# A change to a kernel

A Trainium2 kernel in raw Bass. Each change is traced through the code before it is run; then its result is given, and at the end why.

## The inputs

The reference program's inputs, by name, type and shape:

~~~text
x: float32 [128, 128, 384]
adj: float32 [128, 128, 128]
L0_gnn_Wl: float32 [2, 384, 384]
L0_gnn_bl: float32 [2, 384]
L0_gnn_Ws: float32 [2, 384, 384]
L0_gnn_bs: float32 [2, 384]
L0_gnn_Wr: float32 [2, 384, 384]
L0_gnn_br: float32 [2, 384]
L0_gnn_ln_w: float32 [2, 384]
L0_gnn_ln_b: float32 [2, 384]
L0_ffn_enc_w: float32 [384, 64]
L0_ffn_enc_b: float32 [64]
L0_ffn_sw_w: float32 [64, 8]
L0_ffn_sw_b: float32 [8]
L0_ffn_w1: float32 [8, 384, 64]
L0_ffn_b1: float32 [8, 64]
L0_ffn_w2: float32 [8, 64, 384]
L0_ffn_b2: float32 [8, 384]
~~~

## The kernel

This version passes the check below. Parts that the changes do not touch are left out, as marked.

~~~python
from contextlib import ExitStack
import numpy as np
import concourse.bass as bass
from concourse import mybir
F32 = mybir.dt.float32
F32R = mybir.dt.float32r
I32 = mybir.dt.int32
U32 = mybir.dt.uint32
ALU = mybir.AluOpType
ACT = mybir.ActivationFunctionType
AX_X = mybir.AxisListType.X
P = 128
# ... lines 13 to 18 left out
def build(nc, x, adj, Wl, bl, Ws, bs, Wr, br, ln_w, ln_b,
          enc_w, enc_b, sw_w, sw_b, w1, b1, w2, b2, out):
    B, S, D = x.shape
    L = Wl.shape[0]
    C = D // P
    E, _, R = w1.shape
    TOKENS = B * S
    T = 2
    TILE = T * P
    TILES = TOKENS // TILE + E
    CAP = TOKENS + TILE
    TAIL = E * CAP
    WORDS = D + 4
    SCALE, SHIFT, PROB, ID = D, D + 1, D + 2, D + 3
    BATCH = 4
    RING = 8
# ... lines 35 to 38 left out
    with ctx:
        def sb(name, shape, dt=F32, where=ctx):
            return where.enter_context(nc.sbuf_tensor(name, shape, dt))
        def sem(name):
            return ctx.enter_context(nc.semaphore(name))
        def per_layer(name):
            return [sem(f"{name}{l}") for l in range(L)]
        buckets = nc.dram_tensor("buckets", [TAIL + TILE, WORDS], F32, kind="Internal").ap()
        bank = [ctx.enter_context(nc.psum_tensor(f"bank{k}", [P, 512], F32)) for k in range(8)]
        ident = sb("ident", [P, P])
# ... lines 49 to 57 left out
        wt_in = [sem(f"wt_in{l}") for l in range(L)]
# ... lines 59 to 65 stand in the diff
            "w2_cleared", "w2_high_made", "w2_spare_made", "w2_low_made"))
        scattered = [sem(f"scattered{k}") for k in range(RING)]
# ... lines 68 to 70 left out
        gnn_ctx = ExitStack()
        with gnn_ctx:
# ... lines 73 to 76 left out
            beta = sb("beta", [P, L, D], F32, gnn_ctx)
            def ring_sb(n, name, shape, dt=F32):
                return [sb(f"{name}{k}", shape, dt, gnn_ctx) for k in range(n)]
# ... lines 80 to 86 stand in the diff
            h1 = ring_sb(2, "h1_", [P, D])
            hT = sb("hT", [P, D], F32, gnn_ctx)
            hT_hi = ring_sb(2, "hT_hi", [P, D], F32R)
# ... lines 90 to 98 left out
            ln1_scale = sb("ln1_scale", [P, 1], F32, gnn_ctx)
            ln1_shift = sb("ln1_shift", [P, 1], F32, gnn_ctx)
            row_max, neg_max, exp_sum, sum_all, denom, denom_sq, var_e, out_scale = (
# ... lines 102 to 105 left out
            mv = ring_sb(2, "mv", [P, 2])
# ... lines 107 to 119 stand in the diff
            swb_all = sb("swb_all", [P, E], F32, gnn_ctx)
            ones = sb("ones", [P, P], F32, gnn_ctx)
            earlier = sb("earlier", [P, P], F32, gnn_ctx)
            minus_half = sb("minus_half", [P, 1], F32, gnn_ctx)
            route_w = sb("route_w", [P, C, E], F32, gnn_ctx)
            route_nb = sb("route_nb", [P, E], F32, gnn_ctx)
            rank = sb("rank", [P, E], F32, gnn_ctx)
            ids = sb("ids", [P, BATCH], F32, gnn_ctx)
            below, odds, key_of, placed = (sb(n, [P, BATCH, E], F32, gnn_ctx) for n in (
                "below", "odds", "key_of", "placed"))
            neg_logits = sb("neg_logits", [P, BATCH, E], F32, gnn_ctx)
            lowest, odds_sum, best, dest = (sb(n, [P, BATCH], F32, gnn_ctx) for n in (
                "lowest", "odds_sum", "best", "dest"))
            dest_words = sb("dest_words", [P, RING], I32, gnn_ctx)
# ... lines 134 to 144 left out
            x_loaded = [sem(f"x_loaded{k}") for k in range(2)]
# ... lines 146 to 152 stand in the diff
            carried, first_added, second_added, third_added, counts_ready = map(sem, (
                "carried", "first_added", "second_added", "third_added", "counts_ready"))
            places_done, placed_done, dest_done, ids_done, ids_moved, dest_ready = map(sem, (
                "places_done", "placed_done", "dest_done", "ids_done", "ids_moved", "dest_ready"))
            table = sem("table")
# ... lines 158 to 164 stand in the diff
            delta_ready, deltaT_done, deltaThi_ready, deltaTlo_ready = map(sem, (
                "delta_ready", "deltaT_done", "deltaThi_ready", "deltaTlo_ready"))
            sum_done, denom_done, denomsq_done = map(sem, ("sum_done", "denom_done", "denomsq_done"))
# ... lines 168 to 172 left out
            bn_done, stats_done, eps_added, scale_ready, centred, tail_done, relu_done = map(sem, (
                "bn_done", "stats_done", "eps_added", "scale_ready", "centred", "tail_done", "relu_done"))
            x1_ready = sem("x1_ready")
            hT_bank, turned_bank, score_bank = bank[0], bank[1], bank[7]
            left_bank, right_bank, self_bank = bank[2], bank[3], bank[4]
# ... lines 178 to 184 stand in the diff
            route_parts = setup_bank[:, C * P:C * P + (C + 1) * E]
            weight_banks = (bank[4], bank[5], bank[6])
            LAG = 2
# ... lines 188 to 194 stand in the diff
                return s + B if isinstance(s, int) and s + LAG >= B else s * 2 + (LAG + 1)
            def known(s, l, key):
                return None if isinstance(s, int) and not 0 <= s < B else (s, l, key)
# ... lines 198 to 210 left out
            def slots(i, key):
                for half in range(2):
                    u, w, v = around(i, key, half)
                    if u or (isinstance(i, int) and i == B + LAG and half == 0):
                        yield half, u, w, v, second(i, key, half) if u else None
                    else:
                        yield half, None, None, None, None
            def number(u, half):
                n = place(u[0], u[1])
                return n, n % 2 if isinstance(n, int) else half
            def later(n):
                return not isinstance(n, int) or n > 0
            def steps(eng, step):
                for i in range(0, FIRST):
                    step(i, i)
# ... lines 226 to 251 stand in the diff
                            sp.wait_ge(masks_ready, s)
                        sp.dma_start(adj_in[:], adj[s, :, :]).then_inc(adj_loaded, 16)
# ... lines 254 to 257 left out
                    def step(i, key):
                        if known(i + 3, 0, key + 3):
                            load_x(i + 3, (key + 3) % 2)
                        if known(i + 1, 0, key + 1):
                            load_adj(i + 1)
                        if known(i - LAG, 1, key):
                            load_residual(i - LAG)
# ... lines 265 to 305 left out
                @block.tensor
# ... lines 307 to 313 stand in the diff
                        for c in range(C):
                            last = pe.transpose(hT_bank[:, c * P:(c + 1) * P], rows[:, c * P:(c + 1) * P], ident[:])
                        last.then_inc(hT_done, 1)
# ... lines 317 to 351 left out
                    def aggregate(n, k):
# ... lines 353 to 364 left out
                        pe.wait_ge(deltaTlo_ready, n + 1)
# ... lines 366 to 394 stand in the diff
                        score_bank_free(n, u)
                        pe.wait_ge(counts_ready, s + 1)
                        pe.wait_ge(one_hot_ready, s + 1)
                        if after(s, 1):
                            pe.wait_ge(placed_done, s + 1 - BATCH)
                        side = counts[k // BATCH]
                        pe.matmul(places_of, earlier[:], one_hot[:].rearrange("p t e -> p (t e)"), start=True, stop=False)
                        pe.matmul(places_of, ones[:], side[:, 0:BATCH, :].rearrange("p t e -> p (t e)"),
                                  start=False, stop=True).then_inc(places_done, BATCH)
# ... lines 404 to 425 left out
                    def open_banks():
# ... lines 427 to 429 left out
                        for b in (left_bank, right_bank, self_bank, *ctx_banks):
                            last = pe.matmul(b[:, 0:D], ident_r[:], wT_hi[:, 0, 0, 0, :], start=True, stop=True)
                        last.then_inc(opened, 1)
                    def step(i, key):
                        for half, u, _, v, t in slots(i, key):
                            n = passed(i)
                            if u:
                                n, odd = number(u, half)
                                project_self(u, n, odd)
                                project_left(u, n, odd)
# ... lines 440 to 458 stand in the diff
                                aggregate(n, odd)
                            if u and isinstance(i, int) and i == 0:
# ... lines 461 to 475 left out
                def _(act):
# ... lines 477 to 490 left out
                    def seed_self(u, n):
                        if later(n):
                            act.wait_ge(selfterm_ready, n)
                        act.copy(self_bank[:, 0:D], bias_rep[1][:, u[1], :]).then_inc(selfseed_ready, 1)
# ... lines 495 to 500 stand in the diff
                        act.wait_ge(ln1_scale_ready, s + 1)
# ... lines 502 to 508 stand in the diff
                            act.wait_ge(ctx_done, n)
                        act.copy(left_hi[:], left_bank[:, 0:D]).then_inc(lefthi_ready, 1)
                    def high_right(n):
                        act.wait_ge(right_done, n + 1)
                        act.copy(right_hi[:], right_bank[:, 0:D]).then_inc(righthi_ready, 1)
                    def high_deltaT(n):
                        act.wait_ge(deltaT_done, n + 1)
# ... lines 516 to 554 stand in the diff
                            act.wait_ge(odds_sum_done, s + 1 - BATCH)
                        act.activation(odds[:].rearrange("p t e -> p (t e)"), below[:].rearrange("p t e -> p (t e)"),
                                       ACT.Exp, scale=-1.0).then_inc(odds_ready, BATCH)
# ... lines 558 to 570 left out
                    def high_weights(l):
                        for m in range(3):
                            for dc in range(C):
                                n = (l * 3 + m) * C + dc
# ... lines 575 to 584 stand in the diff
                                seed_left(u, n)
# ... lines 586 to 609 stand in the diff
                    act.dma_start(enc_in[:], enc_w.rearrange("(c p) r -> p c r", p=P)).then_inc(const_in, 16)
                    act.dma_start(sw_in[:], sw_w).then_inc(const_in, 16)
# ... lines 612 to 632 stand in the diff
                        dve.wait_ge(x_loaded[k], 8 * (s - k) + 16)
                        if later(s):
# ... lines 635 to 678 left out
                    def centre(w, n, odd):
                        dve.wait_ge(stats_done, n + 1)
                        o = ctx_banks[odd][:, 0:D]
                        dve.scalar_tensor_tensor(o, o, mv[odd][:, 0:1], gamma[:, w[1], :],
                                                 ALU.subtract, ALU.mult).then_inc(centred, 1)
# ... lines 684 to 691 stand in the diff
                        dve.tensor_tensor(left_lo[:], left_bank[:, 0:D], left_hi[:].bitcast(F32), ALU.subtract
                                          ).then_inc(leftlo_ready, 1)
# ... lines 694 to 709 left out
                    def x1_stats(s, k):
# ... lines 711 to 713 left out
                        dve.bn_stats(x1_bn[:], rows[:, k, 0:D]).then_inc(x1_bn_done, 1)
                        dve.wait_ge(x1_bn_done, s + 1)
                        if later(s):
# ... lines 717 to 727 stand in the diff
                        dve.wait_ge(neg_ready, s + 1)
                        dve.tensor_reduce(lowest[:], neg_logits[:], AX_X, ALU.min).then_inc(lowest_done, BATCH)
                        dve.wait_ge(lowest_done, s + 1)
                        if after(s, 1):
                            dve.wait_ge(odds_ready, s + 1 - BATCH)
# ... lines 733 to 739 stand in the diff
# ... lines 740 to 742 left out
                        dve.scalar_tensor_tensor(key_of[:], below[:], 0.0,
                                                 rank[:].unsqueeze(1).broadcast_to([P, BATCH, E]),
# ... lines 745 to 750 stand in the diff
# ... lines 751 to 755 left out
                    def read_places(s):
                        dve.wait_ge(places_done, s + 1)
                        if after(s, 1):
# ... lines 759 to 776 stand in the diff
# ... lines 777 to 824 left out
                    def constants():
# ... lines 826 to 828 left out
                        for e in range(E):
# ... lines 830 to 835 stand in the diff
                        dve.tensor_scalar(route_w[:], by_chunk, -1.0, None, ALU.mult).then_inc(route_w_made, 1)
                        dve.tensor_tensor(route_nb[:], route_parts[:, C * E:(C + 1) * E], swb_all[:], ALU.add
                                          ).then_inc(route_w_made, 1)
                        dve.wait_ge(route_w_made, 2)
# ... lines 840 to 848 stand in the diff
                            if u:
                                n, odd = number(u, half)
                                masked_sums(u, n, odd)
                            if w:
                                ctx_stats(*number(w, 1 - half))
                            if u:
# ... lines 855 to 889 stand in the diff
# ... lines 890 to 897 left out
                    def first_steps(i, key):
                        step(i, key)
                        if isinstance(i, int) and i == 0:
                            dve.wait_ge(filled, 1)
# ... lines 902 to 907 stand in the diff
                @block.gpsimd
                def _(pool):
# ... lines 910 to 915 left out
                    def residual(s, k):
                        pool.wait_ge(relu_done, s + 1)
# ... lines 918 to 924 stand in the diff
                            pool.wait_ge(x1_rstd_done, s)
                        pool.nop(nofuse=True)
                        pool.tensor_scalar(x1_t[:], x1_mv[:, 1:2], LN_INPUT_EPS, None, ALU.add).then_inc(x1_eps_added, 1)
# ... lines 928 to 934 left out
                    def count(s, k):
# ... lines 936 to 951 left out
                        pool.tensor_tensor(now[:, 3:5, :], now[:, 3:5, :], one_hot[:, 0:2, :], ALU.add
                                           ).then_inc(third_added, BATCH)
# ... lines 954 to 968 stand in the diff
                            pool.wait_ge(delta_ready, place(s - MASKS, 1) + 1)
# ... lines 970 to 995 left out
# ... lines 996 to 1002 stand in the diff
# ... lines 1003 to 1009 left out
                    def step(i, key):
                        for half, u, w, _, t in slots(i, key):
                            if half == 0 and isinstance(i, int) and i < LAG:
                                x_scale(i + 2)
                            if w:
                                layer_scale(*number(w, 1 - half))
# ... lines 1016 to 1039 stand in the diff
                    pool.nop(nofuse=True)
# ... lines 1041 to 1165 left out
                    def step(i, k):
                        if there(i - 1):
                            turn(i - 1, k - 1)
                        if there(i - 2):
                            hidden(i - 2, k - 2)
                        if there(i - 3):
                            output(i - 3, k - 3)
# ... lines 1173 to 1211 left out
                    def step(i, k):
                        if there(i):
                            normalise(i, k)
                        if there(i - 1):
                            pick_w1(i - 1, k - 1)
                            high(i - 1, k - 1)
                        if there(i - 2):
                            gelu(i - 2, k - 2)
# ... lines 1220 to 1252 left out
                    def step(i, k):
                        if there(i):
                            normalise(i, k)
                        if there(i - 1):
                            low(i - 1, k - 1)
                        if there(i - 2):
                            gelu_high(i - 2, k - 2)
                        if there(i - 3):
                            combine(i - 3, (k - 3) % RING)
# ... lines 1262 to 1286 left out
                    def step(i, k):
                        if there(i - 2):
                            gelu_low(i - 2, k - 2)
                        if there(i - 3):
                            store(i - 3, (k - 3) % RING)
# ... lines 1292 to 1315 left out
~~~

## The check

Each version is built for the chip and then run in the instruction-level simulator with its race detector on. The run must end, and the outputs must be finite and agree with the reference within bounds. A version can fail by a data race, a semaphore race, a deadlock, NaN or inf, wrong values, a read of memory that it has not written, or a refusal by the build. The simulator fills memory that was never written with NaN and refuses most reads of bytes that still belong to an earlier tile.

## Change 1, to the kernel above

~~~diff
--- before.py
+++ after.py
@@ -59,7 +59,8 @@
         zeroed, ident_made, ident_r_made = sem("zeroed"), sem("ident_made"), sem("ident_r_made")
         filled, route_consts_made = sem("filled"), sem("route_consts_made")
         wT_done, wT_hi_made, wT_lo_made = sem("wT_done"), sem("wT_hi_made"), sem("wT_lo_made")
-        encT_done, encT_made, encb_made = sem("encT_done"), sem("encT_made"), sem("encb_made")
+        encT_done, enc_summed, enc_mean_made = sem("encT_done"), sem("enc_summed"), sem("enc_mean_made")
+        encT_made, encb_made = sem("encT_made"), sem("encb_made")
         route_done, route_w_made, route_made = sem("route_done"), sem("route_w_made"), sem("route_made")
         w1_high_made, w1_low_made = sem("w1_high_made"), sem("w1_low_made")
         w2_cleared, w2_high_made, w2_spare_made, w2_low_made = map(sem, (
@@ -80,7 +81,7 @@
             stage = sb("stage", [P, 3, L, C, D], F32, gnn_ctx)
             x_in = ring_sb(2, "x_in", [P, D])
             x_res = sb("x_res", [P, D], F32, gnn_ctx)
-            relu_out = sb("relu_out", [P, D], F32, gnn_ctx)
+            tail_out = sb("tail_out", [P, D], F32, gnn_ctx)
             adj_in = sb("adj_in", [P, P], F32, gnn_ctx)
             masks = ring_sb(MASKS, "masks", [P, 3, P])
             h0 = sb("h0_", [P, D], F32, gnn_ctx)
@@ -107,13 +108,14 @@
             rows = sb("rows", [P, RING, WORDS], F32, gnn_ctx)
             row_words = rows[:].bitcast(I32)
             pads = sb("pads", [P, T, WORDS], F32, gnn_ctx)
-            n2 = sb("n2", [P, D], F32, gnn_ctx)
-            n2T = sb("n2T", [P, D], F32, gnn_ctx)
+            x1T = sb("x1T", [P, D], F32, gnn_ctx)
             x1_bn = sb("x1_bn", [P, 6], F32, gnn_ctx)
             x1_mv = sb("x1_mv", [P, 2], F32, gnn_ctx)
             x1_t = sb("x1_t", [P, 1], F32, gnn_ctx)
             enc_in = sb("enc_in", [P, C, R], F32, gnn_ctx)
             encT = sb("encT", [R, C, P], F32, gnn_ctx)
+            enc_sum = sb("enc_sum", [R, 1], F32, gnn_ctx)
+            enc_mean = sb("enc_mean", [R, 1], F32, gnn_ctx)
             sw_in = sb("sw_in", [R, E], F32, gnn_ctx)
             encb_col = sb("encb_col", [R, 1], F32, gnn_ctx)
             encb_wide = sb("encb_wide", [R, P], F32, gnn_ctx)
@@ -146,7 +148,7 @@
             xres_loaded, adj_loaded = map(sem, ("xres_loaded", "adj_loaded"))
             x1_bn_done, x1_stats_done, x1_eps_added, x1_rstd_done, x1_scale_ready = map(sem, (
                 "x1_bn_done", "x1_stats_done", "x1_eps_added", "x1_rstd_done", "x1_scale_ready"))
-            n2_ready, n2T_done, n2T_ready, logits_done = map(sem, ("n2_ready", "n2T_done", "n2T_ready", "logits_done"))
+            x1T_done, x1T_ready, logits_done, logits_read = map(sem, ("x1T_done", "x1T_ready", "logits_done", "logits_read"))
             neg_ready, lowest_done, below_ready, odds_ready, odds_sum_done, prob_ready = map(sem, (
                 "neg_ready", "lowest_done", "below_ready", "odds_ready", "odds_sum_done", "prob_ready"))
             key_done, best_done, one_hot_ready = map(sem, ("key_done", "best_done", "one_hot_ready"))
@@ -158,7 +160,7 @@
             bias_loaded = sem("bias_loaded")
             ln1_bn_done, ln1_stats_done = sem("ln1_bn_done"), sem("ln1_stats_done")
             ln1_eps_added, ln1_rstd_done, ln1_scale_ready = sem("ln1_eps_added"), sem("ln1_rstd_done"), sem("ln1_scale_ready")
-            h_ready = per_layer("h_ready")
+            h0_ready = sem("h0_ready")
             masks_ready = sem("masks_ready")
             hT_done, hT_ready, hThi_ready, hTlo_ready = map(sem, ("hT_done", "hT_ready", "hThi_ready", "hTlo_ready"))
             scores_done, max_done, negmax_ready, exp_done = map(sem, ("scores_done", "max_done", "negmax_ready", "exp_done"))
@@ -178,7 +180,7 @@
             ctx_banks = (bank[5], bank[6])
             setup_bank = bank[1]
             SCORES, EXPO, TURNED = slice(0, P), slice(P, 2 * P), slice(0, 2 * P)
-            TURNED_N2, TURNED_N2_LAST = slice(2 * P, 4 * P), slice(3 * P, 4 * P)
+            TURNED_X1, TURNED_X1_LAST = slice(2 * P, 4 * P), slice(3 * P, 4 * P)
             logits_of = score_bank[:, 2 * P:2 * P + BATCH * E]
             places_of = score_bank[:, 2 * P + BATCH * E:2 * P + 2 * BATCH * E]
             ends_of = score_bank[:, 2 * P + 2 * BATCH * E:2 * P + 2 * BATCH * E + E]
@@ -188,7 +190,7 @@
             UNITS = L * B
             FIRST, LAST = LAG + 1 + 2 * RING, B - 2 - MASKS
             assert (LAST + 1 - FIRST) % RING == 0 and MASKS % 2 == 0 and RING % MASKS == 0 and FIRST % 2 == 1
-            TURN_LAG, LOGIT_LAG, PLACE_LAG = LAG + 2, LAG + 3, LAG + 4
+            TURN_LAG, LOGIT_LAG, CHOICE_LAG, PLACE_LAG, SCATTER_LAG = LAG + 2, LAG + 3, LAG + 4, LAG + 5, LAG + 6
             def place(s, l):
                 if l == 0:
                     return s if isinstance(s, int) and s < LAG else s * 2 - LAG
@@ -226,26 +228,38 @@
                 with eng.Fori(0, (LAST + 1 - FIRST) // RING) as some:
                     for k in range(RING):
                         step(some * RING + (FIRST + k), FIRST + k)
-                for i in range(LAST + 1, B + PLACE_LAG):
+                for i in range(LAST + 1, B + SCATTER_LAG):
                     step(i, i)
             def sample(i, key, lag):
                 return None if isinstance(i, int) and not 0 <= i - lag < B else (i - lag, (key - lag) % RING)
+            def batch_end(i, key, lag):
+                s = sample(i, key, lag)
+                return s if s and s[1] % BATCH == BATCH - 1 else None
+            def leaving(i, key, half):
+                for back in range(2):
+                    end = batch_end(i, key, SCATTER_LAG + back)
+                    if end and isinstance(end[0], int) and end[0] == B - 1:
+                        return [(end[0], end[1], end[1] - n) for n in range(BATCH - 1, -1, -1)] if half == back == 0 else []
+                    if end:
+                        return [(end[0], end[1], end[1] - (BATCH - 1) + 2 * back + half)]
+                return []
             def passed(i):
                 return min(UNITS, UNITS - (B + LAG - i)) if isinstance(i, int) and i >= B else 0
             def after(s, batches):
                 return not isinstance(s, int) or s >= batches * BATCH
             W_PIECES = C + E
-            FIRST_PIECE_STEP = B + PLACE_LAG - W_PIECES
+            FIRST_PIECE_STEP = B + LAG + 4 - W_PIECES
             assert FIRST_PIECE_STEP > LAST
             def piece_of(i):
-                return i - FIRST_PIECE_STEP if isinstance(i, int) and i >= FIRST_PIECE_STEP else None
+                n = i - FIRST_PIECE_STEP if isinstance(i, int) else -1
+                return n if 0 <= n < W_PIECES else None
             CONST_LOADS, BIAS_LOADS, FFN_LOADS = 8, 3, C + 5
             with nc.Block() as block:
                 @block.sync
                 def _(sp):
                     def load_x(s, k):
                         if not isinstance(s, int) or s > 1:
-                            sp.wait_ge(h_ready[0], s - 1)
+                            sp.wait_ge(h0_ready, s - 1)
                         sp.dma_start(x_in[k][:], x[s, :, :]).then_inc(x_loaded[k], 16)
                     def load_adj(s):
                         if later(s):
@@ -307,7 +321,10 @@
                 def _(pe):
                     def turn_h(v, n):
                         s, l, key = v
-                        pe.wait_ge(h_ready[l], s + 1)
+                        if l == 0:
+                            pe.wait_ge(h0_ready, s + 1)
+                        else:
+                            pe.wait_ge(tail_done, place(s, 0) + 1)
                         if later(n):
                             pe.wait_ge(hThi_ready, n)
                         rows = h0 if l == 0 else h1[key % 2]
@@ -366,29 +383,29 @@
                         pe.matmul(o, up_lo, left_hi[:], start=False, stop=False, skip_group_check=True)
                         pe.matmul(o, down_lo, right_hi[:], start=False, stop=True, skip_group_check=True
                                   ).then_inc(ctx_done, 1)
-                    def turn_n2_first(s, n):
-                        pe.wait_ge(n2_ready, s + 1)
+                    def turn_x1_first(s, k, n):
+                        pe.wait_ge(x1_ready, s + 1)
                         pe.wait_ge(deltaTlo_ready, n)
                         if later(s):
-                            pe.wait_ge(n2T_ready, s)
+                            pe.wait_ge(x1T_ready, s)
                         for c in range(2):
-                            pe.transpose(turned_bank[:, (2 + c) * P:(3 + c) * P], n2[:, c * P:(c + 1) * P], ident[:])
-                    def turn_n2_last(s, n):
+                            pe.transpose(turned_bank[:, (2 + c) * P:(3 + c) * P], rows[:, k, c * P:(c + 1) * P], ident[:])
+                    def turn_x1_last(s, k, n):
                         pe.wait_ge(hThi_ready, n)
-                        pe.transpose(hT_bank[:, TURNED_N2_LAST], n2[:, 2 * P:3 * P], ident[:]).then_inc(n2T_done, 1)
+                        pe.transpose(hT_bank[:, TURNED_X1_LAST], rows[:, k, 2 * P:3 * P], ident[:]).then_inc(x1T_done, 1)
                     def score_bank_free(n, u):
                         if u or n == UNITS:
                             pe.wait_ge(delta_ready, n + 1 if u else n)
                         else:
                             pe.wait_ge(exp_done, n + 1)
                     def logits(s, k, n, u):
-                        pe.wait_ge(n2T_ready, s + 1)
+                        pe.wait_ge(x1T_ready, s + 1)
                         score_bank_free(n, u)
                         if not isinstance(s, int) or s >= BATCH:
-                            pe.wait_ge(neg_ready, s - k % BATCH)
+                            pe.wait_ge(logits_read, s - k % BATCH)
                         o = logits_of[:, k % BATCH * E:(k % BATCH + 1) * E]
                         for c in range(C):
-                            last = pe.matmul(o, n2T[:, c * P:(c + 1) * P], route_w[:, c, :],
+                            last = pe.matmul(o, x1T[:, c * P:(c + 1) * P], route_w[:, c, :],
                                              start=(c == 0), stop=(c == C - 1))
                         last.then_inc(logits_done, 1)
                     def places(s, k, n, u):
@@ -440,19 +457,19 @@
                                 project_right(u, n, odd)
                             turning = half == 1 and sample(i, key, TURN_LAG)
                             routed = half == 0 and sample(i, key, LOGIT_LAG)
-                            settled = half == 0 and sample(i, key, PLACE_LAG)
+                            counted = half == 1 and batch_end(i, key, PLACE_LAG)
                             if routed:
                                 logits(*routed, n, u)
-                            if settled and settled[1] % BATCH == BATCH - 1:
-                                places(*settled, n, u)
+                            if counted:
+                                places(*counted, n, u)
                             if turning:
-                                turn_n2_first(turning[0], n)
+                                turn_x1_first(*turning, n)
                             if u:
                                 turn_delta(n)
                             if t:
                                 turn_h(t, n + 2)
                             if turning:
-                                turn_n2_last(turning[0], n + 2 if t else UNITS)
+                                turn_x1_last(*turning, n + 2 if t else UNITS)
                             if v:
                                 scores(n + 1)
                             if u:
@@ -495,6 +512,8 @@
                     def self_term(n, odd):
                         act.wait_ge(self_done, n + 1)
                         act.wait_ge(delta_ready, n + 1)
+                        if not isinstance(n, int) or n > 1:
+                            act.wait_ge(tail_done, n - 1)
                         act.activation(ctx_banks[odd][:, 0:D], self_bank[:, 0:D], ACT.Copy,
                                        scale=sums[odd][:, 1:2]).then_inc(selfterm_ready, 1)
                     def normalise_x(s, k):
@@ -502,7 +521,7 @@
                         if later(s):
                             act.wait_ge(hT_done, place(s - 1, 0) + 1)
                         act.activation(h0[:], x_in[k][:], ACT.Identity, bias=ln1_shift[:, 0:1],
-                                       scale=ln1_scale[:, 0:1]).then_inc(h_ready[0], 1)
+                                       scale=ln1_scale[:, 0:1]).then_inc(h0_ready, 1)
                     def high_left(n):
                         act.wait_ge(left_done, n + 1)
                         if later(n):
@@ -516,39 +535,26 @@
                         if later(n):
                             act.wait_ge(ctx_done, n)
                         act.copy(deltaT_hi[:], turned_bank[:, TURNED]).then_inc(deltaThi_ready, 1)
-                    def copy_hT(n, odd):
+                    def copy_hT(n, odd, l):
+                        kind = (ACT.Copy, ACT.Relu)[l]
                         act.wait_ge(hT_done, n + 1)
                         if later(n):
                             act.wait_ge(scores_done, n)
                             act.wait_ge(hTlo_ready, n)
-                        act.copy(hT[:], hT_bank[:, 0:D]).then_inc(hT_ready, 1)
+                        act.activation(hT[:], hT_bank[:, 0:D], kind).then_inc(hT_ready, 1)
                         if not isinstance(n, int) or n > 1:
                             act.wait_ge(right_done, n - 1)
-                        act.copy(hT_hi[odd][:], hT_bank[:, 0:D]).then_inc(hThi_ready, 1)
-                    def relu(w, n, odd):
-                        s, l, key = w
-                        act.wait_ge(tail_done, n + 1)
-                        if l == 0:
-                            if not isinstance(s, int) or s > 1:
-                                act.wait_ge(hT_done, place(s - 2, 1) + 1)
-                            act.activation(h1[key % 2][:], ctx_banks[odd][:, 0:D], ACT.Relu).then_inc(h_ready[1], 1)
-                        else:
-                            if later(s):
-                                act.wait_ge(x1_ready, s)
-                            act.activation(relu_out[:], ctx_banks[odd][:, 0:D], ACT.Relu).then_inc(relu_done, 1)
-                    def normalise_x1(s, k):
-                        act.wait_ge(x1_scale_ready, s + 1)
-                        if later(s):
-                            act.wait_ge(n2T_done, s)
-                        act.activation(n2[:], rows[:, k, 0:D], ACT.Identity, bias=rows[:, k, SHIFT:SHIFT + 1],
-                                       scale=rows[:, k, SCALE:SCALE + 1]).then_inc(n2_ready, 1)
-                    def copy_n2T(s, n):
-                        act.wait_ge(n2T_done, s + 1)
+                        act.activation(hT_hi[odd][:], hT_bank[:, 0:D], kind).then_inc(hThi_ready, 1)
+                    def relu(s):
+                        act.wait_ge(tail_done, place(s, 1) + 1)
+                        act.activation(tail_out[:], tail_out[:], ACT.Relu).then_inc(relu_done, 1)
+                    def copy_x1T(s, n):
+                        act.wait_ge(x1T_done, s + 1)
                         act.wait_ge(deltaTlo_ready, n)
                         if later(s):
                             act.wait_ge(logits_done, s)
-                        act.copy(n2T[:, 2 * P:3 * P], hT_bank[:, TURNED_N2_LAST])
-                        act.copy(n2T[:, 0:2 * P], turned_bank[:, TURNED_N2]).then_inc(n2T_ready, 1)
+                        act.copy(x1T[:, 2 * P:3 * P], hT_bank[:, TURNED_X1_LAST])
+                        act.copy(x1T[:, 0:2 * P], turned_bank[:, TURNED_X1]).then_inc(x1T_ready, 1)
                     def route_odds(s):
                         act.wait_ge(below_ready, s + 1)
                         if after(s, 1):
@@ -575,10 +581,11 @@
                                 act.wait_ge(wT_done, n + 1)
                                 act.copy(wT_hi[:, l, m, dc, :], weight_banks[n % 3][:, 0:D]).then_inc(wT_hi_made, 1)
                     def step(i, key):
-                        for half, u, w, v, t in slots(i, key):
+                        for half, u, _, v, t in slots(i, key):
                             n = passed(i)
-                            routed = half == 1 and sample(i, key, LOGIT_LAG)
-                            turning = half == 1 and sample(i, key, TURN_LAG)
+                            finished = half == 1 and sample(i, key, LAG + 1)
+                            turned_over = half == 0 and sample(i, key, LOGIT_LAG)
+                            compared = half == 0 and batch_end(i, key, CHOICE_LAG)
                             if u:
                                 n, odd = number(u, half)
                                 exponentials(n, odd)
@@ -586,24 +593,23 @@
                                 seed_right(u, n)
                                 if half == (0 if isinstance(i, int) and i < LAG else 1) and known(i + 2, 0, key + 2):
                                     normalise_x(i + 2, key % 2)
-                            if routed and routed[1] % BATCH == BATCH - 1:
-                                route_odds(routed[0])
-                            if turning:
-                                normalise_x1(*turning)
+                            if turned_over:
+                                copy_x1T(turned_over[0], n)
                             if u:
                                 self_term(n, odd)
                             if v:
                                 seed_self(v, n + 1)
-                            if w:
-                                relu(w, *number(w, 1 - half))
                             if u:
                                 high_left(n)
+                            if finished:
+                                relu(finished[0])
+                            if u:
                                 high_right(n)
                                 high_deltaT(n)
                             if t:
-                                copy_hT(n + 2, odd)
-                            if turning:
-                                copy_n2T(turning[0], n + 1 if u else n)
+                                copy_hT(n + 2, odd, t[1])
+                            if compared:
+                                route_odds(compared[0])
                         piece = piece_of(i)
                         if piece is not None:
                             high_ffn(piece)
@@ -612,21 +618,15 @@
                     act.dma_start(encb_col[:], enc_b.rearrange("(r a) -> r a", a=1)).then_inc(const_in, 16)
                     act.dma_start(swb_all[:], sw_b.partition_broadcast(P)).then_inc(const_in, 16)
                     normalise_x(0, 0)
-                    copy_hT(0, 0)
+                    copy_hT(0, 0, 0)
                     normalise_x(1, 1)
                     for l in range(L):
                         high_weights(l)
                     act.wait_ge(opened, 1)
-                    copy_hT(1, 1)
+                    copy_hT(1, 1, 0)
                     act.wait_ge(bias_loaded, 16 * BIAS_LOADS)
                     seed_self((0, 0, 0), 0)
-                    def first_steps(i, key):
-                        step(i, key)
-                        if isinstance(i, int) and i == 0:
-                            act.wait_ge(encT_done, 1)
-                            act.copy(encT[:], setup_bank[0:R, 0:C * P].rearrange("r (c p) -> r c p", c=C)
-                                     ).then_inc(encT_made, 1)
-                    steps(act, first_steps)
+                    steps(act, step)
                 @block.vector
                 def _(dve):
                     def x_stats(s, k):
@@ -684,8 +684,16 @@
                     def scale_shift(w, n, odd):
                         dve.wait_ge(scale_ready, n + 1)
                         dve.wait_ge(centred, n + 1)
-                        o = ctx_banks[odd][:, 0:D]
-                        dve.scalar_tensor_tensor(o, o, out_scale[odd][:, 0:1], beta[:, w[1], :],
+                        s, l, key = w
+                        if l == 0:
+                            if not isinstance(s, int) or s > 1:
+                                dve.wait_ge(hT_done, place(s - 2, 1) + 1)
+                            o = h1[key % 2][:]
+                        else:
+                            if later(s):
+                                dve.wait_ge(x1_ready, s)
+                            o = tail_out[:]
+                        dve.scalar_tensor_tensor(o, ctx_banks[odd][:, 0:D], out_scale[odd][:, 0:1], beta[:, l, :],
                                                  ALU.mult, ALU.add).then_inc(tail_done, 1)
                     def low_left(n):
                         dve.wait_ge(lefthi_ready, n + 1)
@@ -717,11 +725,17 @@
                             dve.wait_ge(x1_scale_ready, s)
                         dve.nop(nofuse=True)
                         dve.bn_aggr(x1_mv[:], x1_bn[:]).then_inc(x1_stats_done, 1)
-                    def read_logits(s):
+                    def read_logits(s, k):
+                        first = k - (BATCH - 1)
                         dve.wait_ge(logits_done, s + 1)
+                        dve.wait_ge(x1_rstd_done, s + 1)
                         if after(s, 1):
                             dve.wait_ge(below_ready, s + 1 - BATCH)
                         dve.tensor_tensor(neg_logits[:], logits_of.rearrange("p (t e) -> p t e", e=E),
+                                          rows[:, first:first + BATCH, SCALE].unsqueeze(2).broadcast_to([P, BATCH, E]),
+                                          ALU.mult).then_inc(logits_read, BATCH)
+                        dve.wait_ge(logits_read, s + 1)
+                        dve.tensor_tensor(neg_logits[:], neg_logits[:],
                                           route_nb[:].unsqueeze(1).broadcast_to([P, BATCH, E]), ALU.add
                                           ).then_inc(neg_ready, BATCH)
                     def compare_logits(s):
@@ -733,7 +747,7 @@
                             dve.wait_ge(key_done, s + 1 - BATCH)
                         dve.tensor_tensor(below[:], neg_logits[:], lowest[:].unsqueeze(2).broadcast_to([P, BATCH, E]),
                                           ALU.subtract).then_inc(below_ready, BATCH)
-                    def choose(s, k):
+                    def weigh(s, k):
                         first = k - (BATCH - 1)
                         dve.wait_ge(odds_ready, s + 1)
                         dve.tensor_reduce(odds_sum[:], odds[:], AX_X, ALU.add).then_inc(odds_sum_done, BATCH)
@@ -745,6 +759,7 @@
                                                  ALU.is_equal, ALU.mult).then_inc(key_done, BATCH)
                         dve.wait_ge(odds_sum_done, s + 1)
                         dve.reciprocal(rows[:, first:first + BATCH, PROB], odds_sum[:]).then_inc(prob_ready, BATCH)
+                    def choose(s):
                         dve.wait_ge(key_done, s + 1)
                         dve.tensor_reduce(best[:], key_of[:], AX_X, ALU.max).then_inc(best_done, BATCH)
                         dve.wait_ge(best_done, s + 1)
@@ -759,18 +774,21 @@
                             dve.wait_ge(dest_done, s + 1 - BATCH)
                         dve.tensor_tensor(placed[:], places_of.rearrange("p (t e) -> p t e", e=E), one_hot[:], ALU.mult
                                           ).then_inc(placed_done, BATCH)
-                    def destinations(s, k):
+                    def number_rows(s, k):
                         first = k - (BATCH - 1)
                         dve.wait_ge(ids_made, 1)
                         if after(s, 1):
                             dve.wait_ge(ids_moved, s + 1 - BATCH)
                         dve.tensor_copy(row_words[:, first:first + BATCH, ID], ids[:]).then_inc(ids_done, BATCH)
+                        dve.wait_ge(ids_done, s + 1)
+                        dve.tensor_scalar(ids[:], ids[:], float(BATCH * P), None, ALU.add).then_inc(ids_moved, BATCH)
+                    def destinations(s, k):
+                        first = k - (BATCH - 1)
+                        dve.wait_ge(ids_done, s + 1)
                         dve.wait_ge(placed_done, s + 1)
                         if after(s, 1):
                             dve.wait_ge(dest_ready, s + 1 - BATCH)
                         dve.tensor_reduce(dest[:], placed[:], AX_X, ALU.add).then_inc(dest_done, BATCH)
-                        dve.wait_ge(ids_done, s + 1)
-                        dve.tensor_scalar(ids[:], ids[:], float(BATCH * P), None, ALU.add).then_inc(ids_moved, BATCH)
                         dve.wait_ge(dest_done, s + 1)
                         dve.tensor_copy(dest_words[:, first:first + BATCH], dest[:]).then_inc(dest_ready, BATCH)
                     def low_ffn(piece):
@@ -830,6 +848,15 @@
                             dve.memset(counts[1][:, BATCH, e:e + 1], float(e * (CAP // P))).then_inc(filled, 1)
                         dve.wait_ge(ident_made, 1)
                         dve.tensor_copy(ident_r[:], ident[:]).then_inc(ident_r_made, 1)
+                    def centre_encoder():
+                        turned_enc = setup_bank[0:R, 0:C * P]
+                        dve.wait_ge(encT_done, 1)
+                        dve.tensor_reduce(enc_sum[:], turned_enc, AX_X, ALU.add).then_inc(enc_summed, 1)
+                        dve.wait_ge(enc_summed, 1)
+                        dve.tensor_scalar(enc_mean[:], enc_sum[:], 1.0 / D, None, ALU.mult).then_inc(enc_mean_made, 1)
+                        dve.wait_ge(enc_mean_made, 1)
+                        dve.tensor_scalar(encT[:], turned_enc.rearrange("r (c p) -> r c p", c=C), enc_mean[:, 0:1], None,
+                                          ALU.subtract).then_inc(encT_made, 1)
                     def router():
                         dve.wait_ge(route_done, 1)
                         by_chunk = route_parts[:, 0:C * E].rearrange("p (c e) -> p c e", c=C)
@@ -840,9 +867,14 @@
                         dve.tensor_scalar(route_nb[:], route_nb[:], -1.0, None, ALU.mult).then_inc(route_made, 1)
                     def step(i, key):
                         for half, u, w, v, _ in slots(i, key):
-                            measured = half == 0 and sample(i, key, TURN_LAG)
-                            routed = sample(i, key, LOGIT_LAG)
-                            settled = half == 0 and sample(i, key, PLACE_LAG)
+                            measured = half == 1 and sample(i, key, TURN_LAG)
+                            routed = half == 0 and sample(i, key, LOGIT_LAG)
+                            scored = half == 0 and batch_end(i, key, LOGIT_LAG)
+                            known_logits = half == 1 and batch_end(i, key, LOGIT_LAG)
+                            weighed = half == 0 and batch_end(i, key, CHOICE_LAG)
+                            chosen = half == 1 and batch_end(i, key, CHOICE_LAG)
+                            numbered = half == 0 and batch_end(i, key, PLACE_LAG)
+                            counted = half == 1 and batch_end(i, key, PLACE_LAG)
                             if half == 0 and isinstance(i, int) and i < LAG:
                                 x_stats(i + 2, key % 2)
                                 x_moments(i + 2)
@@ -855,35 +887,37 @@
                                 denominator(n, odd)
                             if w:
                                 centre(w, *number(w, 1 - half))
+                                scale_shift(w, *number(w, 1 - half))
+                            if u:
+                                low_left(n)
                             if half == 0 and known(i + 2, 0, key + 2) and not (isinstance(i, int) and i < LAG):
                                 x_stats(i + 2, key % 2)
                                 x_moments(i + 2)
                             if measured:
                                 x1_stats(*measured)
-                            if w:
-                                scale_shift(w, *number(w, 1 - half))
-                            if half == 1 and routed and routed[1] % BATCH == BATCH - 1:
-                                choose(*routed)
                             if u:
-                                low_left(n)
                                 low_right(n)
                                 low_deltaT(n)
-                            if half == 0 and v:
+                            if routed and not u:
+                                dve.wait_ge(logits_done, routed[0] + 1)
+                            if v:
                                 dve.wait_ge(scores_done, n + 2)
-                            if half == 0 and routed and not u:
-                                dve.wait_ge(logits_done, routed[0] + 1)
-                            ended = half == 0 and routed and routed[1] % BATCH == BATCH - 1
-                            placing = settled and settled[1] % BATCH == BATCH - 1
-                            if ended:
-                                read_logits(routed[0])
-                            if placing:
-                                read_places(settled[0])
+                            if scored:
+                                read_logits(*scored)
+                            if counted:
+                                read_places(counted[0])
                             if v:
                                 row_maximum(n + 1, 1 - odd)
-                            if ended:
-                                compare_logits(routed[0])
-                            if placing:
-                                destinations(*settled)
+                            if known_logits:
+                                compare_logits(known_logits[0])
+                            if weighed:
+                                weigh(*weighed)
+                            if chosen:
+                                choose(chosen[0])
+                            if numbered:
+                                number_rows(*numbered)
+                            if counted:
+                                destinations(*counted)
                         piece = piece_of(i)
                         if piece is not None:
                             low_ffn(piece)
@@ -902,6 +936,7 @@
                             dve.wait_ge(const_in, 16 * CONST_LOADS)
                             dve.tensor_scalar(encb_wide[:], ones[0:R, :], encb_col[:, 0:1], None, ALU.mult
                                               ).then_inc(encb_made, 1)
+                            centre_encoder()
                             router()
                     steps(dve, first_steps)
                     tile_table()
@@ -918,7 +953,7 @@
                         pool.wait_ge(xres_loaded, 16 * (s + 1))
                         if not isinstance(s, int) or s >= RING:
                             pool.wait_ge(scattered[k], 16 // RING * (s - k))
-                        pool.tensor_tensor(rows[:, k, 0:D], relu_out[:], x_res[:], ALU.add).then_inc(x1_ready, 1)
+                        pool.tensor_tensor(rows[:, k, 0:D], tail_out[:], x_res[:], ALU.add).then_inc(x1_ready, 1)
                     def x1_scale(s, k):
                         pool.wait_ge(x1_stats_done, s + 1)
                         if later(s):
@@ -954,15 +989,13 @@
                         pool.wait_ge(third_added, s + 1)
                         pool.tensor_tensor(now[:, 4:5, :], now[:, 4:5, :], one_hot[:, 0:1, :], ALU.add
                                            ).then_inc(counts_ready, BATCH)
-                    def scatter(s, k):
-                        for back in range(BATCH - 1, -1, -1):
-                            slot = k - back
-                            pool.wait_ge(dest_ready, s + 1)
-                            pool.nop(nofuse=True)
-                            pool.indirect_dma_start(
-                                buckets, bass.IndirectOffsetOnAxis(ap=dest_words[:, slot:slot + 1].bitcast(U32), axis=0),
-                                rows[:, slot, :], None
-                            ).then_inc(scattered[slot], 16)
+                    def scatter(s, slot):
+                        pool.wait_ge(dest_ready, s + 1)
+                        pool.nop(nofuse=True)
+                        pool.indirect_dma_start(
+                            buckets, bass.IndirectOffsetOnAxis(ap=dest_words[:, slot:slot + 1].bitcast(U32), axis=0),
+                            rows[:, slot, :], None
+                        ).then_inc(scattered[slot], 16)
                     def make_masks(s, key):
                         pool.wait_ge(adj_loaded, 16 * (s + 1))
                         if not isinstance(s, int) or s >= MASKS:
@@ -996,7 +1029,7 @@
                     def x_scale(s):
                         pool.wait_ge(ln1_stats_done, s + 1)
                         if later(s):
-                            pool.wait_ge(h_ready[0], s)
+                            pool.wait_ge(h0_ready, s)
                         pool.nop(nofuse=True)
                         pool.tensor_scalar(ln1_t[:], ln1_mv[:, 1:2], LN_INPUT_EPS, None, ALU.add
                                            ).then_inc(ln1_eps_added, 1)
@@ -1016,24 +1049,23 @@
                             if u:
                                 n, odd = number(u, half)
                                 square_denominator(n, odd)
-                            if half == 0 and known(i + 2, 0, key + 2) and not (isinstance(i, int) and i < LAG):
-                                x_scale(i + 2)
                             if half == 0 and known(i + 1, 0, key + 1):
                                 make_masks(i + 1, key + 1)
                             finished = half == 1 and sample(i, key, LAG + 1)
-                            measured = half == 0 and sample(i, key, TURN_LAG)
-                            routed = half == 1 and sample(i, key, LOGIT_LAG)
-                            settled = half == 1 and sample(i, key, PLACE_LAG)
+                            measured = half == 1 and sample(i, key, TURN_LAG)
+                            chosen = half == 0 and batch_end(i, key, PLACE_LAG)
+                            if chosen:
+                                count(*chosen)
+                            for s, k, slot in leaving(i, key, half):
+                                scatter(s, slot)
+                            if finished:
+                                residual(*finished)
+                            if half == 0 and known(i + 2, 0, key + 2) and not (isinstance(i, int) and i < LAG):
+                                x_scale(i + 2)
                             if measured:
                                 x1_scale(*measured)
-                            if finished:
-                                residual(*finished)
-                            if routed and routed[1] % BATCH == BATCH - 1:
-                                count(*routed)
                             if t:
                                 split_hT(n + 2, odd)
-                            if settled and settled[1] % BATCH == BATCH - 1:
-                                scatter(*settled)
                     pool.memset(minus_half[:], -0.5)
                     pool.memset(ident[:], 0.0).then_inc(zeroed, 1)
                     pool.wait_ge(zeroed, 1)
~~~

### Trace

1. The hunks in order.
 - Semaphores `enc_summed`, `enc_mean_made` added.
 - `relu_out` becomes `tail_out`.
 - `n2`, `n2T` become `x1T`; `enc_sum`, `enc_mean` are new.
 - `n2_ready` goes; `logits_read` and the `x1T_*` names come; `h_ready` becomes `h0_ready`.
 - The lags are now TURN 4, LOGIT 5, CHOICE 6, PLACE 7, SCATTER 8, and the last step is B+7. New helpers are `batch_end`, `leaving` and a bounded `piece_of`.
 - PE: layer-1 `turn_h` waits `tail_done`; `rows` is transposed into banks 1 and 0; `places` moves to half 1.
 - ACT: ReLU is folded into `copy_hT`; `relu` works in place; `copy_x1T` moves to half 0; `normalise_x1` and the encT copy go.
 - DVE: `scale_shift` writes SBUF, logits are scaled, the encoder is centred, and the choice is spread over more halves.
 - Pool: count, residual, scale and scatter are reordered.

2. Algebra. Is dropping the normalisation before the router sound? The logit is rstd·Σ(x−mean)·W, equal to rstd·Σx·(W−mean(W)). `centre_encoder` subtracts each R row's mean over D, and `read_logits` multiplies by `rows[..., SCALE]`, then adds `route_nb`. The sign stays in `route_w`, scaled by −1.0. The values close.

3. Setup at step 0. DVE runs `encb_made`, waits `encT_done`, reduces, scales, subtracts and increments `encT_made` by 1, as ACT did. Each dependent instruction waits on its predecessor's semaphore. `enc_mean` is a [R,1] pointer scalar and only one tensor input is in PSUM, so the operands are legal. PE's lines there are left out; DVE has finished step 0 by then and holds nothing else PE is shown to need.

4. Layer 0 to 1. DVE writes `h1[key % 2]` after `hT_done >= place(s-2,1)+1`; for s=5 that is place(3,1)+1=10, so the old contents were turned. `turn_h` waits `tail_done >= place(s,0)+1`. ReLU commutes with transposition, and both `hT` and `hT_hi` receive it. This closes.

5. Context banks. ACT no longer reads them, so does `self_term(n)` overwrite a bank DVE still reads? It waits `tail_done >= n-1`, meaning unit n−2, the former user of that parity, is done. `tail_out`: DVE waits `x1_ready >= s`, which follows ACT's in-place ReLU and Pool's read for s−1. Both close.

6. SHIFT words. `normalise_x1` waited `x1_scale_ready`; that wait is gone. For s<B−1, DVE's `x1_stats(s+1)` waits it. For s=B−1 no such step exists. Pool issues `x1_scale(B-1)` at i=B+3, and at B+6 `count` waits on Pool's own `third_added`. Each Q7 core works in order, and an instruction completes when all eight are done (the Trainium skill, GPSIMD Engine Reference), so the SHIFT write is complete before the scatter. This closes.

7. Scatter ring. For the batch ending s=3, `leaving` gives slot 0 at i=11 half 0, slot 1 at half 1, slots 2 and 3 at i=12. `residual(8,0)` at i=11 half 1 waits `scattered[0] >= 16`, issued one half earlier. `residual(9,1)` is at i=12 half 1, after slot 1. In the loop the same offsets hold by key. At i=B+7 half 0 all four last slots leave, and half 1 returns []. Each slot goes once. PROB and ID writes follow `x1_ready` through logits and odds, hence after `scattered`. No deadlock is seen.

8. Banks 0 and 1. `copy_x1T(i-5)` reads both in half 0. PE's `logits` in that half waits `x1T_ready >= s+1` before `turn_delta` and `turn_h` write these banks. In half 1 `turn_x1_last` writes bank 0 after `turn_h(n+2)`; `copy_hT(n+2)` waits `scores_done >= n+2`, issued by PE after that transpose. DVE's reads of bank 1 in `low_deltaT` are covered by `deltaTlo_ready`. These close, and they show that whole banks are being kept apart, not only columns.

9. Bank 7, middle trips. `logits_of`, `places_of` and the scores share it. DVE's `read_places` is now in half 1, after `scores_done >= n+2`. The next PE writer is the next half's `logits`, behind `score_bank_free`: with u present it waits `delta_ready >= n+1` for the new unit. That unit's delta depends on the row maximum, which DVE runs after `read_places`, and on ACT's exponentials, which follow that maximum. Middle trips close.

10. Bank 7, tail. `assert (LAST + 1 - FIRST) % RING == 0` with even MASKS dividing RING gives MASKS=4 and B a multiple of 8, so the last two batch ends are B−5 and B−1. For s=B−5, `places` and `read_places` run at i=B+2 half 1, where u and v are None and n=UNITS. PE then issues `turn_x1_first(B-2)` and `turn_x1_last`, and at i=B+3 half 0 `logits(B-2)`, which writes bank 7. Does anything hold that write until DVE has read `places_of`?
 - `x1T_ready >= B-1` comes from ACT's copy, which waits `x1T_done`, `deltaTlo_ready >= UNITS` and `logits_done`.
 - `delta_ready >= UNITS` was met at the last unit, step B+1.
 - `logits_read >= s - k % BATCH` is B−4, met by the batch read at i=B half 0, before `read_places(B-5)`.
 - `x1_ready >= B-1` comes from Pool at i=B+1.

 No printed wait depends on `placed_done` for B−5 or on any DVE instruction after it.

11. Does ACT's path supply the order? Before `copy_x1T(B-2)` ACT runs `relu(B-1)`, whose `tail_done` comes from DVE at B+2 half 0, ahead of `read_places` in half 1. `high_ffn` is left out; it may wait on DVE's previous piece, but nothing printed shows a wait for a piece at or after DVE's step B+2. The order is not supplied.

12. Before the change the batch B−5 had its `read_places` at i=B+1 half 0, with a unit still running, and the next `logits` at B+2 waited `delta_ready >= UNITS`, which follows it. The last batch had no logits after it. So the uncovered pair is new: the slide to lag 7 moved the read past the last unit.

13. Is disjointness of columns enough? `logits_of` slot 2 and `places_of` differ in bytes, but the Trainium skill's PSUM page says a TensorE write and a VectorE access in one bank and quadrant at the same time raise a collision even at disjoint columns. Both span all 128 partitions. By estimate DVE's short read usually ends before three transposes, two ACT copies and the matmuls begin, so a detector comparing only actual times could miss it.

14. Other places. `read_logits(B-1)` at B+4 is followed by `places(B-1)`, which waits `one_hot_ready`. `read_places(B-1)` has no later logits. `number_rows` reuses `ids` behind `ids_moved`, and `ids_done` guards the add. Pieces still end at B+5.

15. Weighing. Values, counts and queue cycles close. The one fault found is DVE's `read_places(B-5)` against PE's `logits(B-2)` in bank 7, which no printed semaphore orders. The forecast is a data race of the PSUM bank kind, with doubt over the unseen `high_ffn` waits and over whether the detector judges by order or by time.

Verdict before the run: it fails with a data race (chance of passing: 40 in 100).

### Result

The version failed with a data race.

~~~text
PsumBankConflict: PSUM bank conflict (core 0): PE WRITE(bank7) and the earlier DVE READ(bank7) both use PSUM bank 7, partitions 0-31, and nothing orders them: the earlier instruction is DVE instruction #5342 and engine PE is only synchronized with DVE instructions through #5337.
Prior Instruction I-10549 : DVE TensorTensor out=[dt.float32@placed_set:[[32, 128], [1, 32]]] in=[dt.float32@bank7_set+288:[[512, 128], [1, 32]], dt.float32@one_hot_set:[[32, 128], [1, 32]]] op=AluOpType.mult  update:S[placed_done]+=4
Current Instruction I-4876 :  PE Matmult wait:S[logits_read]>=124 out=[dt.float32@bank7_set+272:[[512, 128], [1, 8]]] in=[dt.float32@route_w_set:[[24, 128], [1, 8]], dt.float32@x1T_set:[[384, 128], [1, 128]]] start_tensor_calc=True stop_tensor_calc=False tile_size=(128, 128) tile_position=(0, 0) 
~~~

## Trying a fix

Step 10 found it: DVE instruction #5342 is `read_places(B-5)`, updating `placed_done`, and PE is synchronized only through #5337. The PE matmul is `logits(B-2)`: its wait `logits_read>=124` is `s - k % BATCH` for s=126, so B=128. PE needs `placed_done >= s - 2`, here 124.

~~~diff
--- before.py
+++ after.py
@@ -404,4 +404,6 @@
                         if not isinstance(s, int) or s >= BATCH:
                             pe.wait_ge(logits_read, s - k % BATCH)
+                            if not u and k % BATCH == BATCH - 2:
+                                pe.wait_ge(placed_done, s - 2)
                         o = logits_of[:, k % BATCH * E:(k % BATCH + 1) * E]
                         for c in range(C):
~~~

The wait counts the batch ending at s-3, whose `places` PE issued in the preceding half, and `placed_done` fires when DVE's read completes. It acts only for s=B-2. DVE reaches that read before it waits for these logits, so no cycle arises; the last increment needs a later `places` on PE. The main risk is a later fault in the tail, such as `ends_of` in bank 7, whose lines are left out. Chance of passing: 86 in 100.

The patched version passed the check.

The run confirms that ordering PE's tail logits after DVE's `read_places` lets the check pass; the patched version was not run on a chip. The wait cures the fault: it asks for the count which that read itself posts. It gives up only the overlap of that read with `logits(B-2)` and the PE work behind it, and keeps every part of the change. The feared later fault at `ends_of` did not show, and the printed code shows no other place to mend.

## Why change 1 failed

The rule, from the Trainium skill's PSUM page and enforced by the message, is that a TensorE write and a VectorE read of one bank and quadrant need an order. Before the change the read came one half ahead of the last unit's end, so `delta_ready >= UNITS` held the next `logits`.

A chip is exposed too: if the two overlap, the PSUM page gives `PSUM_COLLISION` and wrong data. How often they would overlap is not run.

The trace in hindsight. The forecast of the trace was right, by the right cause. Steps 10 to 12 decided it.

Step 10 is false in "gives MASKS=4 and B a multiple of 8": FIRST is 19, so the assert asks B ≡ 4+MASKS modulo 8, and MASKS 2 or 8 would pass with other B. It is B=128, inferred from the message, that makes the assert fix MASKS at 4; the assert alone does not.

Step 13's guess that a detector comparing only actual times could miss the pair is settled: the message judges by order ("nothing orders them"). Step 11's doubt over the left-out `high_ffn` waits is settled as well; they gave no order. The patched version passed, so no second fault was hidden from the check.

To carry over. When a pipeline stage that reads a PSUM bank moves to a later lag or half, recheck the drain steps after the last unit: a wait that ordered it through that unit's semaphore is already met there, and disjoint columns do not help.
